# A change to a kernel

A Trainium2 kernel in raw Bass. Each change is traced through the code before it is run; then its result is given, and at the end why.

## The inputs

The reference program's inputs, by name, type and shape:

~~~text
x: float32 [6250, 256]
src: int32 [200000]
dst: int32 [200000]
L0_gnn_W: float32 [3, 256, 256]
L0_gnn_al: float32 [3, 8, 32]
L0_gnn_ar: float32 [3, 8, 32]
L0_gnn_b: float32 [3, 256]
L0_mix_Wq: float32 [256, 256]
L0_mix_Wkv: float32 [512, 256]
L0_mix_Wproj: float32 [256, 256]
L0_mix_bproj: float32 [256]
L0_ffn_gamma: float32 [256]
L0_ffn_beta: float32 [256]
L0_ffn_Wr: float32 [256, 8]
L0_ffn_br: float32 [8]
L0_ffn_W1: float32 [8, 256, 512]
L0_ffn_b1: float32 [8, 512]
L0_ffn_W2: float32 [8, 512, 256]
L0_ffn_b2: float32 [8, 256]
~~~

## The kernel

This version passes the check below. Parts that the changes do not touch are left out, as marked.

~~~python
import numpy as np
import concourse.bass as bass
from concourse import mybir
from contextlib import ExitStack
F32 = mybir.dt.float32
BF16 = mybir.dt.bfloat16
I32 = mybir.dt.int32
U32 = mybir.dt.uint32
U16 = mybir.dt.uint16
ALU = mybir.AluOpType
ACT = mybir.ActivationFunctionType
AX = mybir.AxisListType
P = 128
N = 6250
E = 200000
C = 256
H = 8
D = C // H
LAYERS = 3
NT = -(-N // P)
NP = NT * P
CH = 4
SLOT = CH * P
RING = 4
LEAST = 5
CTL = 10
BLK = P + P // D
THIRD = 21846
CELL = 64
SHIFT = (SLOT // CELL).bit_length() - 1
CELLS = 32
EP = CELLS * CELL * P
NO_NODE = 65535
BIG = 4096
EXT = C + 3 * H
MSG = H * (D + 1)
ROW = MSG + 2 * H
UV = 2 * H
PARTS = 3
EXPERTS = 8
HID = 512
HB = HID // P
SLOPE = 0.2
LEAK = 0.01
EPS = 1e-5
R_LOGIT, R_MAX, R_INDEX, R_D, R_T, R_W12, R_W = 0, 8, 16, 24, 28, 32, 40
SAFE = 60.0
LOW = -1e30
K_ID, K_IOTA, K_BASE, K_VALID, K_CELL, K_CINV, K_TRI, K_LAST, K_MASK, K_ONE, K_NODE = (
    0, P, 2 * P, 2 * P + NT + 1, 2 * P + 2 * NT + 1, 2 * P + 2 * NT + 1 + CELLS, 2 * P + 2 * NT + 1 + 2 * CELLS,
    2 * P + 3 * NT + 1 + 2 * CELLS, 2 * P + 3 * NT + 2 + 2 * CELLS, 3 * P + 3 * NT + 2 + 2 * CELLS,
    4 * P + 3 * NT + 2 + 2 * CELLS)
K_PREV = K_NODE + NT + 1
K_NEXT = K_PREV + NT
K_ALL = K_NEXT + NT
def constants():
    k = np.zeros((P, K_ALL), np.float32)
    p = np.arange(P)[:, None]
    k[:, K_ID:K_IOTA] = np.eye(P)
    k[:, K_IOTA:K_BASE] = np.arange(P)
    k[:, K_BASE:K_VALID] = P * np.arange(NT + 1)
    k[:, K_VALID:K_CELL] = p + P * np.arange(NT) < N
    cell = p * CELLS + np.arange(CELLS)
    k[:, K_CELL:K_CINV] = cell + 1
    k[:, K_CINV:K_TRI] = BIG - cell
    k[:, K_TRI:K_LAST] = p < np.arange(NT)
    k[:, K_LAST] = np.arange(P) == NT - 1
    k[:, K_MASK:K_ONE] = p // D == np.arange(P) // D
    k[:, K_ONE:K_NODE] = 1
    k[:, K_NODE:K_PREV] = p + P * np.arange(NT + 1)
    k[:, K_PREV:K_NEXT] = p == np.arange(NT) - 1
    k[:, K_NEXT:] = p == np.arange(NT) + 1
    return k
def build(nc, a, out):
    es = ExitStack()
    with es:
        def sb(name, shape, dt=F32):
            return es.enter_context(nc.sbuf_tensor(name, shape, dt))
        def sem(name):
            return es.enter_context(nc.semaphore(name))
        table = [nc.dram_tensor(f"table{l}", (NP, ROW), F32).ap() for l in range(LAYERS)]
        xnT_d = nc.dram_tensor("xnT_d", (NT, P, C), F32).ap()
        qT_d = nc.dram_tensor("qT_d", (NT, P, C), F32).ap()
        ctl_d = nc.dram_tensor("ctl_d", (NT, CTL), I32).ap()
        dst16_d = nc.dram_tensor("dst16_d", (EP,), U16).ap()
        kc = sb("kc", [P, K_ALL])
        ident, iota = kc[:, K_ID:K_IOTA], kc[:, K_IOTA:K_BASE]
        ones = kc[:, K_ONE:K_ONE + P]
        node = kc[:, K_NODE:K_PREV]
        base, valid = kc[:, K_BASE:K_VALID], kc[:, K_VALID:K_CELL]
        res = sb("res", [P, NT, C])
        wext = sb("wext", [P, LAYERS, 2, EXT])
        b_bc = sb("b_bc", [P, LAYERS, C])
        bproj = sb("bproj", [P, C])
        wqT = sb("wqT", [P, 2, C])
        wkvT = sb("wkvT", [P, 2, 2 * C])
        wpT = sb("wpT", [P, 2, C])
        w1 = sb("w1", [P, EXPERTS, 2, HID])
        w2 = sb("w2", [P, EXPERTS, HB, C])
        b1 = sb("b1", [P, EXPERTS * HB])
        b2 = sb("b2", [EXPERTS, C])
        wr = sb("wr", [P, 2, EXPERTS])
        gb = sb("gb", [P, 4])
        br = sb("br", [P, EXPERTS])
        eler = sb("eler", [P, NT, 3 * H])
        uv = sb("uv", [P, NT, UV])
        uvb = sb("uvb", [P, NT + 1, PARTS, UV], BF16)
        meta = sb("meta", [P, RING, CH, 2], I32)
        dstb = sb("dstb", [P, RING, SLOT], U16)
        iota_t = sb("iota_t", [P, P])
        gat = sb("gat", [P, RING, CH, ROW])
        dl = sb("dl", [P, CH])
        sel = sb("sel", [P, CH, P])
        selT = sb("selT", [P, SLOT], BF16)
        lg2 = sb("lg2", [P, CH, UV])
        lg = sb("lg", [P, CH, H])
        msg = sb("msg", [P, 2, CH, MSG])
        zb = sb("zb", [P, MSG], BF16)
        ctl = sb("ctl", [1, NT, CTL], I32)
        small = sb("small", [P, 512])
        ismall = sb("ismall", [P, 64], I32)
        bst = sb("bst", [P, 7, 6])
        bag = sb("bag", [P, 7, 2])
        deviate = sb("deviate", [P, 1])[:]
        warm = sb("warm", [P, 2])
        xn = sb("xn", [P, 2, C])
        xT = sb("xT", [P, 2, 2, P])
        hrow = sb("hrow", [P, 2, ROW])
        rec = sb("rec", [P, H])
        region = sb("region", [P, 3584])
        dcell = region[:, 0:CELLS * CELL].bitcast(I32).rearrange("p (a b) -> p a b", b=CELL)
        albc = region[:, 2048:2048 + LAYERS * C].rearrange("p (l c) -> p l c", c=C)
        arbc = region[:, 2816:2816 + LAYERS * C].rearrange("p (l c) -> p l c", c=C)
        d16 = msg[:, 0, :, :].rearrange("p c m -> p (c m)")[:, 0:EP // P // 2].bitcast(U16)
        hit = gat[:, :, :, :].rearrange("p a b c -> p (a b c)")
        xnTs = region[:, 0:256].rearrange("p (b n) -> p b n", b=2)
        span_flag = ismall[0:1, 8:9]
        second = msg[:, 1, :, :].rearrange("p c m -> p (c m)")
        mv = second[:, 0:2 * NT].rearrange("p (t w) -> p t w", w=2)
        rstd = second[:, 2 * NT:3 * NT]
        seg = msg[:, 0, :, :].rearrange("p c m -> p (c m)")[:, 0:H * P].rearrange("p (h n) -> p h n", h=H)
        neg = region[:, 256:768]
        epos = region[:, 768:1280]
        kq = region[:, 1280:1792]
        vx = region[:, 1792:1792 + C + 1]
        ctxk = region[:, 2060:2060 + 2 * BLK].rearrange("p (b n) -> p b n", b=2)
        ats = region[:, 2316 + 8:2572 + 8]
        qTs = region[:, 2580:2836].rearrange("p (b n) -> p b n", b=2)
        den = region[:, 2836:2844].rearrange("p (b h) -> p b h", b=2)
        att = region[:, 2844:3100]
        gT = region[:, 0:1024].rearrange("p (s b n) -> p s b n", s=2, b=HB)
        yacc = region[:, 1024:1536].rearrange("p (s c) -> p s c", s=2)
        rt = region[:, 1536:1600]
        wT = region[0:EXPERTS, 1700:1828]
        mi8 = region[:, 1830:1838].bitcast(U32)
        def by_head(x):
            return x.rearrange("p (h d) -> p h d", h=H)
        bank = [es.enter_context(nc.psum_tensor(f"bank{i}", [P, 512], F32)) for i in range(8)]
        acc = bank[0]
        uv_p = bank[2]
        y_psum = (bank[1], bank[7])
        q_psum = bank[1][:, 0:C]
        tp = hp = bank[3]
        ex_p = bank[4][:, 0:CH * H].rearrange("p (c h) -> p c h", h=H)
        first_tp, first_hp = (tp, bank[2]), (bank[4], bank[5])
        bias_p = y_psum[1][:, C:2 * C]
        x_in, k_in, w_in, d_in, late_in = map(sem, ("x_in", "k_in", "w_in", "d_in", "late_in"))
        ext_ready, var_ready, std_ready, flags_ready, flagsT_ready, slots_ready, sums_ready, ctl_ready = map(
            sem, ("ext_ready", "var_ready", "std_ready", "flags_ready", "flagsT_ready", "slots_ready", "sums_ready",
                  "ctl_ready"))
        std_taken = sem("std_taken")
        ctl_out, ctl_in, zeros_ready = sem("ctl_out"), sem("ctl_in"), sem("zeros_ready")
        ranges_ready, prev_ready, d16_ready, d16_out = map(sem, ("ranges_ready", "prev_ready", "d16_ready", "d16_out"))
        xn_ready, xn_free, xT_psum, xT_ready = map(sem, ("xn_ready", "xn_free", "xT_psum", "xT_ready"))
        xT_out = [sem("xT_out0"), sem("xT_out1")]
        h_done, hp_free = ([sem(f"{n}{l}") for l in range(LAYERS)] for n in ("h_done", "hp_free"))
        row_out = [[sem(f"row_out{l}_{b}") for b in range(2)] for l in range(LAYERS)]
        (meta_in, dst_in, meta_ready, gathered, selT_ready, uv_ready, logit_ready, ex_ready,
         msg_ready, agg_done, acc_free) = (
            [sem(f"{n}{l}") for l in range(LAYERS)] for n in (
                "meta_in", "dst_in", "meta_ready", "gathered",
                "selT_ready", "uv_ready", "logit_ready", "ex_ready", "msg_ready",
                "agg_done", "acc_free"))
        xo_ready, xoT_psum, xoT_ready = (
            [sem(f"{n}{l}") for l in range(LAYERS - 1)] for n in ("xo_ready", "xoT_psum", "xoT_ready"))
        seg_free, seg_meta, seg_rows, seg_max, seg_turned = (
            [sem(f"{n}{l}") for l in range(LAYERS)] for n in ("seg_free", "seg_meta", "seg_rows", "seg_max", "seg_turned"))
        extremes, extremesT, spread, spread_done, span_ready, uvb_ready, slot_taken, seg_taken, round_taken = map(
            sem, ("extremes", "extremesT", "spread", "spread_done", "span_ready", "uvb_ready", "slot_taken", "seg_taken", "round_taken"))
        selT_first = [sem(f"selT_first{l}") for l in range(LAYERS)]
        slot_in = [[sem(f"slot_in{l}_{r}") for r in range(RING)] for l in range(LAYERS)]
        xnT_in, mix_psum, exp_ready, kq_ready, mix_free, q_out, ctx_done, ctx_ready = map(
            sem, ("xnT_in", "mix_psum", "exp_ready", "kq_ready", "mix_free", "q_out",
                  "ctx_done", "ctx_ready"))
        qT_in, at_psum, at_ready, atT_psum, ats_ready, o_psum, o_free = map(
            sem, ("qT_in", "at_psum", "at_ready", "atT_psum", "ats_ready", "o_psum", "o_free"))
        f_var, f_std = sem("f_var"), sem("f_std")
        f_xn, f_tp, f_xT, f_lg, f_d, f_t, f_w, f_wT_p, f_wT, f_h, f_g, f_y, f_yd, f_acc = map(
            sem, ("f_xn", "f_tp", "f_xT", "f_lg", "f_d", "f_t", "f_w", "f_wT_p", "f_wT", "f_h", "f_g",
                  "f_y", "f_yd", "f_acc"))
        f_out = sem("f_out")
        ROWS = [[16 * (NT // 2 + 2), 16 * (NT // 2 + 1)]] + [[16 * (NT + 1), 0]] * (LAYERS - 1)
        LATE = 12
        AHEAD = RING
        block = es.enter_context(nc.Block())
        def tile_slots(eng, T, columns=(3, 9)):
            row = ctl[0:1, bass.ds(T, 1), columns[0]:columns[1]].rearrange("a b c -> a (b c)")
            _, values = nc.values_load_multi_w_load_instructions(row, engines=[eng.engine], min_val=0, max_val=TOTAL_MAX)
            return values
        def tile_loads(eng, T):
            row = ctl[0:1, bass.ds(T, 1), 0:5].rearrange("a b c -> a (b c)")
            _, values = nc.values_load_multi_w_load_instructions(row, engines=[eng.engine], min_val=0, max_val=EP - SLOT)
            return values
        def ring_rounds(eng):
            return eng.value_load(ctl[0:1, 0:1, 9:10].rearrange("a b c -> a (b c)"), min_val=NT // RING, max_val=TOTAL_MAX // RING)
        def exact_asked(eng, l):
            eng.wait_ge(ctl_in, 16)
            eng.wait_ge(span_ready, l + 1)
            return eng.value_load(span_flag, min_val=0, max_val=1)
        SLOTS_MAX = EP // SLOT + RING
        TOTAL_MAX = NT * SLOTS_MAX
        @block.sync
        def _(sp):
            sp.dma_start(dcell, a["dst"].rearrange("(p a b) -> p a b", p=P, b=CELL)).then_inc(d_in, 16)
            sp.dma_start(kc[:], a["consts"]).then_inc(k_in, 16)
            for l in range(LAYERS):
                sp.dma_start(wext[:, l, :, 0:C], a["W"][l].rearrange("(k p) c -> p k c", p=P)).then_inc(w_in, 16)
            sp.dma_start(albc, a["al"].rearrange("(a l) c -> a l c", a=1).to_broadcast([P, LAYERS, C])).then_inc(w_in, 16)
            sp.dma_start(arbc, a["ar"].rearrange("(a l) c -> a l c", a=1).to_broadcast([P, LAYERS, C])).then_inc(w_in, 16)
            sp.dma_start(res[:], a["x"].rearrange("(t p) c -> p t c", p=P)).then_inc(x_in, 16)
            for dst, src in ((b_bc[:], a["b"].rearrange("(a l) c -> a l c", a=1).to_broadcast([P, LAYERS, C])),
                             (bproj[:], a["bproj"].rearrange("(a c) -> a c", a=1).to_broadcast([P, C])),
                             (br[:], a["br"].rearrange("(a c) -> a c", a=1).to_broadcast([P, EXPERTS])),
                             (wqT[:], a["wqT"].rearrange("(k p) c -> p k c", p=P)),
                             (wkvT[:], a["wkvT"].rearrange("(k p) c -> p k c", p=P)),
                             (wpT[:], a["wpT"].rearrange("(k p) c -> p k c", p=P)),
                             (w1[:, :, :, :], a["W1"].rearrange("e (k p) h -> p e k h", p=P)),
                             (w2[:, :, :, :], a["W2"].rearrange("e (k p) c -> p e k c", p=P)),
                             (b1[:], a["b1"]), (b2[:], a["b2"]), (gb[:], a["gb"]),
                             (wr[:], a["Wr"].rearrange("(k p) c -> p k c", p=P))):
                sp.dma_start(dst, src).then_inc(late_in, 16)
            sp.wait_ge(d16_ready, 1)
            sp.dma_start(dst16_d.rearrange("(p e) -> p e", p=P), d16).then_inc(d16_out, 16)
            sp.wait_ge(ctl_ready, 1)
            sp.dma_start(ctl_d, ismall[0:NT, 16:16 + CTL]).then_inc(ctl_out, 16)
            sp.wait_ge(ctl_out, 16)
            sp.dma_start(ctl[:], ctl_d.rearrange("(a t) c -> a t c", a=1)).then_inc(ctl_in, 16)
            def first_store(T, b):
                sp.wait_ge(xT_ready, T + 1)
                sp.dma_start(xnT_d[bass.ds(T, 1), :, :].rearrange("a p c -> (a p) c"),
                             xT[:, b, :, :].rearrange("p a b -> p (a b)")).then_inc(xT_out[b], 16)
                sp.wait_ge(hp_free[0], T + 3)
                sp.dma_start(table[0][bass.ds(T * P, P), :], hrow[:, b, :]).then_inc(row_out[0][b], 16)
# ... lines 254 to 260 left out
                def edges_of(g, start, first):
                    return nc.s_assert_within(start + (g - first) * SLOT, 0, EP - SLOT,
                                              skip_runtime_bounds_check_because="a tile's slots end inside the padding")
# ... lines 264 to 290 left out
        def _(pool):
            pool.memset(zb[:], 0.0).then_inc(zeros_ready, 1)
            pool.memset(hrow[:], 1.0).then_inc(zeros_ready, 1)
            pool.wait_ge(ctl_in, 16)
            rounds = ring_rounds(pool)
            for l in range(LAYERS):
                def gather_row(r, c, s_done):
                    pool.indirect_dma_start(gat[:, r, c, :], None, table[l],
                                            bass.IndirectOffsetOnAxis(meta[:, r, c, 0:1].bitcast(U32), 0)
                                            ).then_inc(s_done, 16)
                def announce(r, turn):
                    pool.wait_ge(slot_in[l][r], 16 * CH * turn)
                    pool.sem_inc(gathered[l], 1)
# ... lines 304 to 327 left out
        def _(act):
            def row_copy(T, b, l, turn, psum):
                act.wait_ge(row_out[l][b], 16 * turn)
                act.wait_ge(h_done[l], T + 1)
                act.activation(by_head(hrow[:, b, 0:MSG])[:, :, 0:D], psum[:, 0:C].rearrange("p (h d) -> p h d", h=H), ACT.Copy)
                act.activation(hrow[:, b, MSG:ROW], psum[:, C:C + UV], ACT.Copy)
                act.activation(eler[:, bass.ds(T, 1), :].rearrange("p a c -> p (a c)"), psum[:, C:EXT], ACT.Copy).then_inc(hp_free[l], 1)
            for b in range(2):
# ... lines 336 to 339 left out
            def deviations(T, count, turn):
                act.wait_ge(var_ready, turn)
                act.activation(rstd[:, bass.ds(T, count)], rstd[:, bass.ds(T, count)], ACT.Sqrt).then_inc(std_ready, 1)
            deviations(0, 3, 1)
            def first_copy(T, b, turn):
                act.wait_ge(xT_out[b], 16 * turn)
                act.wait_ge(xT_psum, T + 1)
                act.activation(xT[:, b, :, :].rearrange("p a b -> p (a b)"), first_tp[b][:, 0:C], ACT.Copy).then_inc(xT_ready, 1)
            first_copy(0, 0, 1)
            def first_pair(i):
                first_copy(2 * i + 1, 1, i + 1)
                row_copy(2 * i, 0, 0, i + 1, first_hp[0])
                first_copy(2 * i + 2, 0, i + 2)
                row_copy(2 * i + 1, 1, 0, i + 1, first_hp[1])
# ... lines 354 to 360 left out
            def deviation(T):
                act.wait_ge(f_var, T + 1)
                act.activation(deviate, deviate, ACT.Sqrt).then_inc(f_std, 1)
            def gelu(T, e):
                act.wait_ge(f_h, EXPERTS * T + e + 1)
                for k in range(HB):
                    last = act.activation(gT[:, e % 2, k, :], bank[5 + e % 2][:, k * P:(k + 1) * P], ACT.Gelu,
                                          bias=b1[:, e * HB + k:e * HB + k + 1])
                last.then_inc(f_g, 1)
            def to_features(T):
                act.wait_ge(f_tp, T + 1)
                for c in range(2):
                    act.activation(xT[:, 0, c, :], tp[:, c * P:(c + 1) * P], ACT.Identity,
                                   bias=gb[:, 2 + c:3 + c], scale=gb[:, c:c + 1]).then_inc(f_xT, 1)
            def router_tanh(T):
                act.wait_ge(f_d, T + 1)
                act.activation(rt[:, R_T:R_T + 1], rt[:, R_D:R_D + 1], ACT.Tanh, scale=0.5).then_inc(f_t, 1)
            def weights_copy(T):
                act.wait_ge(f_wT_p, T + 1)
                act.activation(wT, hp[0:EXPERTS, P:2 * P], ACT.Copy).then_inc(f_wT, 1)
            def store_tile(T):
                act.wait_ge(f_acc, T + 1)
                act.wait_ge(f_out, 16 * (T + 2))
                act.dma_start(out[bass.ds(T * P, P), :], yacc[:, bass.ds(T % 2, 1), :].rearrange("p a c -> p (a c)")
                              ).then_inc(f_out, 16)
            for l in range(LAYERS):
# ... lines 387 to 392 left out
                def warm_exp():
                    act.drain()
                    act.activation(warm[:, 1:2], warm[:, 0:1], ACT.Exp)
                def weigh(n):
                    act.wait_ge(logit_ready[l], n)
                    act.activation(ex_p, lg[:], ACT.Exp).then_inc(ex_ready[l], 1)
                def turned(T):
                    act.wait_ge(xoT_psum[l], T + 1)
                    act.activation(xT[:, 0, :, :].rearrange("p a b -> p (a b)"), tp[:, 0:C], ACT.Copy).then_inc(xoT_ready[l], 1)
                def next_rows(T):
                    row_copy(T, 0, l + 1, T + 1, hp)
                    act.drain()
                    act.dma_start(table[l + 1][bass.ds(T * P, P), :], hrow[:, 0, :]).then_inc(row_out[l + 1][0], 16)
# ... lines 406 to 422 left out
                    def after(part):
                        if part == 1 and previous is not None:
                            turned(previous)
                        if part == 2:
                            if l == 0:
                                act.wait_ge(mix_psum, T + 1)
                                act.wait_ge(mix_free, T + 1)
                                act.activation(vx[:, 0:C], bank[5][:, C:2 * C], ACT.Copy)
                                act.activation(neg[:, 0:C], bank[5][:, 0:C], ACT.Relu, scale=-1.0)
                                act.activation(neg[:, C:2 * C], q_psum, ACT.Relu, scale=-1.0)
                            if previous is not None:
                                next_rows(previous)
                            if l == 0:
                                load_input((T + 1) % NT)
                                act.drain()
                                act.activation(epos, neg, ACT.Exp, scale=-1.0).then_inc(exp_ready, 1)
                            if l == 1:
                                act.wait_ge(at_psum, T + 1)
                                load_queries((T + 1) % NT)
                        if part == 3 and l == 1:
                            act.wait_ge(atT_psum, T + 1)
                            act.activation(ats, bank[7][:, 0:C], ACT.Copy).then_inc(ats_ready, 1)
                        if part == 4 and l == 0:
                            act.wait_ge(kq_ready, T + 1)
                            act.dma_start(qT_d[bass.ds(T, 1), :, :].rearrange("a p c -> (a p) c"), kq[:, C:2 * C]).then_inc(q_out, 16)
# ... lines 448 to 475 left out
                def last_tile(T, expert, following, done):
                    pairs(T, lambda part: experts(part, expert, following, done, True))
                def load_input(T):
                    act.dma_start(xnTs.rearrange("p b n -> p (b n)"),
                                  xnT_d[bass.ds(T, 1), :, :].rearrange("a p c -> (a p) c")).then_inc(xnT_in, 16)
                def load_queries(T):
                    act.dma_start(qTs.rearrange("p b n -> p (b n)"),
                                  qT_d[bass.ds(T, 1), :, :].rearrange("a p c -> (a p) c")).then_inc(qT_in, 16)
                if l == 0:
                    act.activation(warm[:, 0:1], zb[:, 0:1], ACT.Copy)
                    act.drain()
                    act.activation(warm[:, 1:2], warm[:, 0:1], ACT.Exp)
# ... lines 488 to 497 left out
                else:
# ... lines 499 to 507 left out
                    for part in range(5):
                        experts(part, NT - 2, NT - 1, NT - 3, False)
                    for part in range(5):
                        experts(part, NT - 1, None, NT - 2, False)
                    store_tile(NT - 1)
                if l == 0:
                    act.wait_ge(q_out, 16 * (NT + 1))
        @block.vector
        def _(dve):
            dve_v = nc.vector
            def res_tile(T):
                return res[:, bass.ds(T, 1), :].rearrange("p a c -> p (a c)")
# ... lines 520 to 527 left out
            NC = NT * CELLS
# ... lines 529 to 630 left out
            def stats(T, count):
                for j in range(count):
                    dve_v.bn_stats(bst[:, j, :], res_tile(T + j))
                dve.drain()
                for j in range(count):
                    dve_v.bn_aggr(bag[:, j, :], bst[:, j, :])
                dve.drain()
                dve_v.tensor_copy(mv[:, bass.ds(T, count), :], bag[:, 0:count, :])
                dve_v.tensor_scalar(rstd[:, bass.ds(T, count)], bag[:, 0:count, 1], EPS, None, ALU.add).then_inc(var_ready, 1)
            def inverse(T, count, turn):
                dve.wait_ge(std_ready, turn)
                dve.sem_inc(std_taken, 1)
                dve_v.reciprocal(rstd[:, bass.ds(T, count)], rstd[:, bass.ds(T, count)])
                dve.drain()
            def first(T, b):
                dve.wait_ge(xn_free, T + 1)
                dve_v.tensor_scalar(xn[:, b, :], res_tile(T), mv[:, bass.ds(T, 1), 0:1].rearrange("p a b -> p (a b)"),
                                    rstd[:, bass.ds(T, 1)], ALU.subtract, ALU.mult).then_inc(xn_ready, 1)
# ... lines 649 to 659 left out
            def normalise(T):
                dve.wait_ge(f_std, T + 1)
                dve_v.reciprocal(deviate, deviate)
                dve.drain()
                dve_v.tensor_scalar(xn[:, 1, :], res_tile(T), bag[:, 0, 0:1], deviate, ALU.subtract, ALU.mult).then_inc(f_xn, 1)
            def largest_two(T):
                lgt, mx, i8 = (rt[:, at:at + 8] for at in (R_LOGIT, R_MAX, R_INDEX))
                dve.wait_ge(f_lg, T + 1)
                dve_v.tensor_tensor(lgt, hp[:, 0:EXPERTS], br[:], ALU.add)
                dve.drain()
                dve_v.max(mx, lgt)
                dve.drain()
                dve_v.max_index(mi8, mx, lgt)
                dve_v.tensor_tensor(rt[:, R_D:R_D + 1], mx[:, 0:1], mx[:, 1:2], ALU.subtract).then_inc(f_d, 1)
                dve.drain()
                dve_v.tensor_copy(i8, mi8)
            def weights(T):
                i8, t, w12 = rt[:, R_INDEX:R_INDEX + 8], rt[:, R_T:R_T + 1], rt[:, R_W12:R_W12 + 2]
                wf, tmp = rt[:, R_W:R_W + EXPERTS], rt[:, R_LOGIT:R_LOGIT + EXPERTS]
                dve.wait_ge(f_t, T + 1)
                dve_v.tensor_scalar(w12[:, 0:1], t, 0.5, 0.5, ALU.mult, ALU.add)
                dve_v.tensor_scalar(w12[:, 1:2], t, -0.5, 0.5, ALU.mult, ALU.add)
                dve.drain()
                dve_v.tensor_scalar(wf, iota[:, 0:EXPERTS], i8[:, 0:1], w12[:, 0:1], ALU.is_equal, ALU.mult)
                dve_v.tensor_scalar(tmp, iota[:, 0:EXPERTS], i8[:, 1:2], w12[:, 1:2], ALU.is_equal, ALU.mult)
                dve.drain()
                dve_v.tensor_tensor(wf, wf, tmp, ALU.add).then_inc(f_w, 1)
                dve.drain()
            def out_tile(T):
                return yacc[:, bass.ds(T % 2, 1), :].rearrange("p a c -> p (a c)")
            def gather_expert(T, e):
                dve.wait_ge(f_y, EXPERTS * T + e + 1)
                if e == 0:
                    dve.wait_ge(f_out, 16 * (T + 1))
                dve_v.scalar_tensor_tensor(out_tile(T), y_psum[e % 2][:, 0:C], rt[:, R_W + e:R_W + e + 1],
                                           res_tile(T) if e == 0 else out_tile(T), ALU.mult, ALU.add).then_inc(f_yd, 1)
                dve.drain()
            def finish_tile(T):
                dve.wait_ge(f_y, EXPERTS * T + EXPERTS)
                dve_v.tensor_tensor(out_tile(T), out_tile(T), bias_p, ALU.add)
                dve.drain()
                gather_expert(T, EXPERTS - 1)
                dve.sem_inc(f_acc, 1)
# ... lines 703 to 720 left out
            def exact_maxima(l):
                dve.sem_inc(seg_free[l], 1)
                with dve.If(exact_asked(dve, l) > 0), dve.Fori(0, NT) as T:
                    shift, first, _, _, last, _ = tile_slots(dve, T)
                    dve_v.memset(seg, LOW)
                    with dve.Fori(first, last + 1) as g:
# ... lines 727 to 733 left out
                        for c in range(CH):
                            for h in range(H):
                                dve_v.scalar_tensor_tensor(seg[:, h, :], sel[:, c, :], gat[:, 0, c, MSG + h:MSG + h + 1],
                                                           seg[:, h, :], ALU.add, ALU.max)
                            dve.drain()
# ... lines 739 to 799 left out
            for l in range(LAYERS):
# ... lines 801 to 813 left out
                def selectT(g, T, done):
                    dve.wait_ge(meta_ready[l], g)
                    dve_v.tensor_scalar(selT[:], dstb[:, bass.ds(g % RING, 1), :].rearrange("p a e -> p (a e)"),
                                        node[:, bass.ds(T, 1)], None, ALU.is_equal).then_inc(done, 1)
                selectT(1, 0, selT_first[l])
                def rows_of(g):
                    return gat[:, bass.ds(g % RING, 1), :, :].rearrange("p a c w -> p (a c) w")
                def logits(T, g, n, g_next, T_next, opening=False):
                    dve.wait_ge(uv_ready[l], n)
                    dve_v.tensor_reduce(lg2[:], uv_p[:, 0:CH * PARTS * UV].rearrange("p (c k w) -> p c w k", k=PARTS, w=UV), AX.X, ALU.add)
                    dve.drain()
                    if opening:
                        dve_v.tensor_scalar(iota_t[:], iota, base[:, bass.ds(T, 1)], None, ALU.add)
                    dve.wait_ge(gathered[l], g)
                    dve_v.tensor_tensor(lg2[:], rows_of(g)[:, :, MSG:ROW], lg2[:], ALU.add)
                    dve.drain()
                    dve_v.tensor_tensor(lg[:], lg2[:, :, 0:H], lg2[:, :, H:UV], ALU.max).then_inc(logit_ready[l], 1)
                    selectT(g_next, T_next, selT_ready[l])
                def messages(g, n):
                    dve.wait_ge(ex_ready[l], n)
                    dve_v.scalar_tensor_tensor(
                        msg[:, bass.ds(n % 2, 1), :, :].rearrange("p a c (h d) -> p (a c) h d", h=H),
                        ex_p.unsqueeze(3).to_broadcast([P, CH, H, D + 1]), 1.0,
                        rows_of(g)[:, :, 0:MSG].rearrange("p c (h d) -> p c h d", h=H), ALU.min, ALU.mult)
                def select(g, n):
                    dve.wait_ge(agg_done[l], n)
                    dve_v.tensor_tensor(sel[:], iota_t[:].unsqueeze(1).to_broadcast([P, CH, P]),
                                        meta[:, bass.ds(g % RING, 1), :, 1:2].rearrange("p a c w -> p (a c) w").to_broadcast([P, CH, P]),
                                        ALU.is_equal).then_inc(msg_ready[l], 1)
                xo = xn[:, 0, :]
                def divide(T, n_next):
                    dve.wait_ge(agg_done[l], n_next)
                    dve_v.tensor_scalar(rec[:], by_head(acc[:, 0:MSG])[:, :, D], 1e-37, None, ALU.max)
                    dve.drain()
                    dve_v.reciprocal(rec[:], rec[:])
                    dve.drain()
                    dve_v.tensor_tensor(by_head(xo), by_head(acc[:, 0:MSG])[:, :, 0:D],
                                        rec[:].unsqueeze(2).to_broadcast([P, H, D]), ALU.mult).then_inc(acc_free[l], 1)
                def activate(T):
                    dve.drain()
                    dve_v.tensor_tensor(xo, xo, b_bc[:, l, :], ALU.add)
                    dve.drain()
                    if l + 1 < LAYERS:
                        dve_v.scalar_tensor_tensor(xo, xo, LEAK, xo, ALU.mult, ALU.max).then_inc(xo_ready[l], 1)
                    else:
                        dve_v.tensor_tensor(res_tile(T), res_tile(T), xo, ALU.add)
                        dve.drain()
                        dve_v.bn_stats(bst[:, 0, :], res_tile(T))
                        dve.drain()
                        dve_v.bn_aggr(bag[:, 0, :], bst[:, 0, :])
                        dve.drain()
                        dve_v.tensor_scalar(deviate, bag[:, 0, 1:2], 1.0 + EPS, EPS * EPS, ALU.mult, ALU.add).then_inc(f_var, 1)
                def pairs(T, previous, after):
                    shift, first = tile_slots(dve, T, (3, 5))
                    n_first = dve.snap(first + shift)
                    logits(T, first, n_first, first + 1, T, True)
                    messages(first, n_first)
                    end1, end2, last, g_next = tile_slots(dve, T, (5, 9))
                    if previous is not None:
                        divide(previous, n_first)
                    select(first, n_first)
                    if previous is not None:
                        activate(previous)
                    after(0)
                    for part, (begin, end) in enumerate(((first + 1, end1), (end1, end2), (end2, last))):
                        with dve.Fori(begin, end) as g:
                            n = dve.snap(g + shift)
                            logits(T, g, n, g + 1, T)
                            messages(g, n)
                            select(g, n)
                        after(1 + part)
                    n_last = dve.snap(last + shift)
                    logits(T, last, n_last, g_next, T + 1)
                    messages(last, n_last)
                    select(last, n_last)
                    after(4)
                def attend(T):
                    at_p = bank[5][:, 0:2 * BLK].rearrange("p (b n) -> p b n", b=2)
                    dve.wait_ge(at_psum, T + 1)
                    dve_v.tensor_scalar(den, at_p[:, :, P:BLK], 1e-6, None, ALU.max)
                    dve.drain()
                    dve_v.reciprocal(den, den)
                    dve.drain()
                    dve_v.tensor_tensor(att.rearrange("p (b h d) -> p b h d", b=2, d=D), at_p[:, :, 0:P].rearrange("p b (h d) -> p b h d", d=D),
                                        den.unsqueeze(3).to_broadcast([P, 2, P // D, D]), ALU.mult).then_inc(at_ready, 1)
                def attended(T):
                    dve.wait_ge(o_psum, T + 1)
                    dve_v.tensor_tensor(res_tile(T), res_tile(T), bank[6][:, 0:C], ALU.add).then_inc(o_free, 1)
                def tile(T, previous):
                    def after(part):
                        if l == 0 and part == 3:
                            dve.wait_ge(mix_free, T + 1)
                            dve.wait_ge(q_out, 16 * (T + 1))
                            dve.wait_ge(exp_ready, T + 1)
                            dve_v.tensor_copy(vx[:, C:C + 1], valid[:, bass.ds(T, 1)])
                            dve_v.scalar_tensor_tensor(kq[:, 0:C], bank[5][:, 0:C], 0.0, epos[:, 0:C], ALU.max, ALU.add)
                            dve_v.scalar_tensor_tensor(kq[:, C:2 * C], q_psum, 0.0, epos[:, C:2 * C], ALU.max, ALU.add).then_inc(kq_ready, 1)
                        if l == 1 and part == 1 and previous is not None:
                            attended(previous)
                        if l == 1 and part == 2:
                            attend(T)
                    pairs(T, previous, after)
                if l + 1 < LAYERS:
                    tile(0, None)
                    with dve.Fori(1, NT) as T:
                        tile(T, T - 1)
                    shift, _, _, _, last, _ = tile_slots(dve, NT - 1)
                    divide(NT - 1, dve.snap(last + shift + 1))
                    activate(NT - 1)
                    if l == 1:
                        attended(NT - 1)
                else:
                    dve.sem_inc(f_yd, 2)
                    def last_tile(T, expert, following, done):
                        def after(part):
                            if part == 0 and done is not None:
                                finish_tile(done)
                            experts(part, expert, following)
                        pairs(T, following, after)
                    last_tile(0, None, None, None)
                    last_tile(1, None, 0, None)
                    last_tile(2, 0, 1, None)
                    with dve.Fori(3, NT) as T:
                        last_tile(T, T - 2, T - 1, T - 3)
                    shift, _, _, _, last, _ = tile_slots(dve, NT - 1)
                    divide(NT - 1, dve.snap(last + shift + 1))
                    activate(NT - 1)
                    finish_tile(NT - 3)
                    for part in range(5):
                        experts(part, NT - 2, NT - 1)
                    finish_tile(NT - 2)
                    for part in range(5):
                        experts(part, NT - 1, None)
                    finish_tile(NT - 1)
                if l == 0:
                    dve.wait_ge(ctx_done, 1)
                    mask = kc[:, K_MASK:K_MASK + P]
                    for b in range(2):
                        dve_v.tensor_tensor(ctxk[:, b, 0:P], bank[6 + b][:, b * P:(b + 1) * P], mask, ALU.mult)
                        dve_v.tensor_scalar(ctxk[:, b, P:BLK], mask.rearrange("p (h d) -> p h d", d=D)[:, :, 0], bank[6 + b][:, C:C + 1], None, ALU.mult)
                    dve.drain()
                    dve.sem_inc(ctx_ready, 1)
        @block.tensor
        def _(pe):
            pe.wait_ge(k_in, 16)
            pe.wait_ge(flags_ready, 1)
            fl = small[:, 128:128 + 2 * NT].rearrange("p (w t) -> p w t", w=2)
            pe.matmul(tp[0:NT, 0:P], fl[:, 0, :], ident, start=True, stop=True)
            pe.matmul(tp[0:NT, P:2 * P], fl[:, 1, :], ident, start=True, stop=True).then_inc(flagsT_ready, 1)
            pe.wait_ge(ranges_ready, 1)
            pe.matmul(tp[0:NT, 258:259], kc[0:NT, K_PREV:K_PREV + NT], small[0:NT, 238:239], start=True, stop=True).then_inc(prev_ready, 1)
            pe.wait_ge(slots_ready, 1)
            held = small[0:NT, 239:242]
            pe.matmul(tp[0:NT, 260:263], kc[0:NT, K_TRI:K_TRI + NT], held, start=True, stop=True)
            pe.matmul(tp[0:NT, 263:266], ones[0:NT, 0:NT], held, start=True, stop=True)
            pe.matmul(tp[0:NT, 266:269], kc[0:NT, K_NEXT:K_NEXT + NT], held, start=True, stop=True).then_inc(sums_ready, 1)
            pe.wait_ge(ctl_ready, 1)
            pe.wait_ge(ext_ready, 1)
            pe.wait_ge(zeros_ready, 2)
            pe.sem_inc(xn_free, 2)
            def project(T, l, b, hp, s_before=None):
                pe.wait_ge(hp_free[l], T + 1)
                for k in range(2):
                    last = pe.matmul(hp[:, 0:EXT], xT[:, b, k, :], wext[:, l, k, :], start=(k == 0), stop=(k == 1))
                    if k == 0 and s_before is not None:
                        last.then_inc(s_before, 1)
                last.then_inc(h_done[l], 1)
            def turn_tile(src, s_done, tp=tp):
                pe.transpose(tp[:, 0:P], src[:, 0:P], ident)
                pe.transpose(tp[:, P:2 * P], src[:, P:C], ident).then_inc(s_done, 1)
            def first(T, b):
                pe.wait_ge(xn_ready, T + 2)
                turn_tile(xn[:, 1 - b, :], xT_psum, first_tp[1 - b])
                pe.wait_ge(xT_ready, T + 1)
                project(T, 0, b, first_hp[b], xn_free)
            pe.wait_ge(xn_ready, 1)
            turn_tile(xn[:, 0, :], xT_psum, first_tp[0])
            with pe.Fori(0, NT // 2) as i:
                first(2 * i, 0)
                first(2 * i + 1, 1)
            pe.wait_ge(xT_ready, NT)
            project(NT - 1, 0, 0, first_hp[0])
            def zeros(dst, start, stop):
                return pe.matmul(dst, zb[:, 0:P], zb[:, 0:dst.shape[1]], start=start, stop=stop)
            def turn_next(T):
                pe.wait_ge(f_xn, T + 1)
                turn_tile(xn[:, 1, :], f_tp)
            def route(T):
                pe.wait_ge(f_xT, 2 * (T + 1))
                for c in range(2):
                    last = pe.matmul(hp[:, 0:EXPERTS], xT[:, 0, c, :], wr[:, c, :], start=(c == 0), stop=(c == 1))
                last.then_inc(f_lg, 1)
            def turn_weights(T):
                pe.wait_ge(f_w, T + 1)
                pe.matmul(hp[0:EXPERTS, P:2 * P], rt[:, R_W:R_W + EXPERTS], ident, start=True, stop=True).then_inc(f_wT_p, 1)
            def up(e):
                for k in range(HB):
                    for c in range(2):
                        last = pe.matmul(bank[5 + e % 2][:, k * P:(k + 1) * P], w1[:, e, c, k * P:(k + 1) * P],
                                         xT[:, 0, c, :], start=(c == 0), stop=(c == 1))
                last.then_inc(f_h, 1)
            def down(T, e):
                pe.wait_ge(f_g, EXPERTS * T + e + 1)
                pe.wait_ge(f_yd, EXPERTS * T + e + 1)
                if e + 1 == EXPERTS:
                    pe.wait_ge(f_wT, T + 1)
                    pe.matmul(bias_p, wT, b2[:], start=True, stop=True)
                for k in range(HB):
                    last = pe.matmul(y_psum[e % 2][:, 0:C], gT[:, e % 2, k, :], w2[:, e, k, :],
                                     start=(k == 0), stop=(k == HB - 1))
                last.then_inc(f_y, 1)
            def experts(part, T, following):
                if part == 0 and T is not None:
                    route(T)
                    up(0)
                    up(1)
                    down(T, 0)
                if part in (1, 2, 3) and T is not None:
                    up(2 * part)
                    down(T, 2 * part - 1)
                    if part == 2:
                        turn_weights(T)
                    up(2 * part + 1)
                    down(T, 2 * part)
                if part == 3 and following is not None:
                    if T is not None:
                        pe.wait_ge(f_wT, T + 1)
                    turn_next(following)
                if part == 4 and T is not None:
                    down(T, 7)
            for l in range(LAYERS):
                pe.wait_ge(extremes, l + 1)
                pe.matmul(tp[0:2 * H, 0:P], small[:, 0:2 * H], ident, start=True, stop=True).then_inc(extremesT, 1)
                pe.wait_ge(spread, l + 1)
                pe.matmul(tp[:, 0:2 * H], ones[0:2 * H, :], small[0:2 * H, 32:48], start=True, stop=True).then_inc(spread_done, 1)
                def prepare(T):
                    for c in range(CH):
                        last = pe.matmul(uv_p[:, c * PARTS * UV:(c + 1) * PARTS * UV], selT[:, c * P:(c + 1) * P],
                                         uvb[:, bass.ds(T, 1), :, :].rearrange("p a k w -> p (a k w)"), start=True, stop=True)
                    last.then_inc(uv_ready[l], 1)
                def prepare_next(m, T):
                    pe.wait_ge(selT_ready[l], m)
                    prepare(T)
                with pe.If(exact_asked(pe, l) > 0), pe.Fori(0, NT) as T:
                    pe.wait_ge(seg_max[l], T + 1)
                    for h in range(H):
                        last = pe.transpose(bank[6 + h // 4][:, (h % 4) * P:(h % 4 + 1) * P], seg[:, h, :], ident)
                    last.then_inc(seg_turned[l], 1)
                pe.wait_ge(uvb_ready, l + 1)
                if l == 0:
                    pe.wait_ge(late_in, 16 * LATE)
                    pe.sem_inc(mix_free, 1)
                    for b in range(2):
                        zeros(bank[6 + b][:, 0:C + 1], True, False)
                pe.wait_ge(selT_first[l], 1)
                prepare(0)
                def aggregate(m, opens=False, closes=False):
                    pe.wait_ge(msg_ready[l], m)
                    for c in range(CH):
                        last = pe.matmul(acc[:, 0:MSG], sel[:, c, :], msg[:, bass.ds(m % 2, 1), c, :].rearrange("p a m -> p (a m)"),
                                         start=opens and c == 0, stop=closes and c + 1 == CH)
                    last.then_inc(agg_done[l], 1)
                def pairs(T, after):
                    shift, first = tile_slots(pe, T, (3, 5))
                    ahead = pe.snap(shift + AHEAD)
                    m0 = pe.snap(first + ahead)
                    prepare_next(m0, T)
                    m1, m2, m3 = (pe.snap(v + ahead) for v in tile_slots(pe, T, (5, 8)))
                    pe.wait_ge(acc_free[l], T + 1)
                    aggregate(m0, opens=True)
                    after(0)
                    for part, (begin, end) in enumerate(((m0 + 1, m1), (m1, m2), (m2, m3))):
                        with pe.Fori(begin, end) as m:
                            prepare_next(m, T)
                            aggregate(m)
                        after(1 + part)
                    prepare_next(m3, T + 1)
                    aggregate(m3, closes=True)
                    after(4)
                def turn_last(T):
                    pe.wait_ge(xo_ready[l], T + 1)
                    pe.wait_ge(hp_free[l + 1], T + 1)
                    turn_tile(xn[:, 0, :], xoT_psum[l])
                def project_last(T):
                    pe.wait_ge(xoT_ready[l], T + 1)
                    project(T, l + 1, 0, hp)
                def tile(T, previous):
                    def after(part):
                        if part == 0 and previous is not None:
                            turn_last(previous)
                        if part == 1:
                            if previous is not None:
                                project_last(previous)
                            if l == 0:
                                pe.wait_ge(xnT_in, 16 * (T + 1))
                                for c in range(2):
                                    pe.matmul(bank[5][:, :], xnTs[:, c, :], wkvT[:, c, :], start=(c == 0), stop=(c == 1))
                                for o in range(2):
                                    for c in range(2):
                                        last = pe.matmul(q_psum[:, o * P:(o + 1) * P], wqT[:, c, o * P:(o + 1) * P],
                                                         xnTs[:, c, :], start=(c == 0), stop=(c == 1))
                                last.then_inc(mix_psum, 1)
                            else:
                                pe.wait_ge(ctx_ready, 1)
                                pe.wait_ge(qT_in, 16 * (T + 1))
                                for b in range(2):
                                    last = pe.matmul(bank[5][:, b * BLK:(b + 1) * BLK], qTs[:, b, :], ctxk[:, b, :], start=True, stop=True)
                                last.then_inc(at_psum, 1)
                        if part == 4 and l == 0:
                            pe.wait_ge(kq_ready, T + 1)
                            for b in range(2):
                                last = pe.matmul(bank[6 + b][:, 0:C + 1], kq[:, b * P:(b + 1) * P], vx, start=False, stop=False)
                            last.then_inc(mix_free, 1)
                        if part == 3 and l == 1:
                            pe.wait_ge(at_ready, T + 1)
                            turn_tile(att, atT_psum, bank[7])
                        if part == 4 and l == 1:
                            pe.wait_ge(ats_ready, T + 1)
                            pe.wait_ge(o_free, T + 1)
                            for b in range(2):
                                last = pe.matmul(bank[6][:, 0:C], ats[:, b * P:(b + 1) * P], wpT[:, b, :], start=(b == 0), stop=(b == 1))
                            last.then_inc(o_psum, 1)
                    pairs(T, after)
                if l + 1 < LAYERS:
                    tile(0, None)
                    with pe.Fori(1, NT) as T:
                        tile(T, T - 1)
                    turn_last(NT - 1)
                    project_last(NT - 1)
                else:
                    def last_tile(T, expert, following):
                        pairs(T, lambda part: experts(part, expert, following))
                    last_tile(0, None, None)
                    last_tile(1, None, 0)
                    last_tile(2, 0, 1)
                    with pe.Fori(3, NT) as T:
                        last_tile(T, T - 2, T - 1)
                    for part in range(5):
                        experts(part, NT - 2, NT - 1)
                    for part in range(5):
                        experts(part, NT - 1, None)
                if l == 0:
                    zeros(bank[6][:, 0:C + 1], False, True)
                    zeros(bank[7][:, 0:C + 1], False, True).then_inc(ctx_done, 1)
def kernel(**inputs):
    import concourse.bacc as bacc
    from concourse.bass_utils import run_bass_kernel_spmd
    v = {n: np.asarray(x) for n, x in inputs.items()}
    edges = np.zeros((EP, 2), np.int32)
    edges[:, 1] = NO_NODE
    edges[:E, 0] = v["src"]
    edges[:E, 1] = v["dst"]
    x = np.zeros((NP, C), np.float32)
    x[:N] = v["x"]
    named = {
        "x": x, "edges": edges.reshape(-1), "dst": np.ascontiguousarray(edges[:, 1]), "consts": constants(),
        "W": v["L0_gnn_W"], "al": v["L0_gnn_al"].reshape(LAYERS, C), "ar": v["L0_gnn_ar"].reshape(LAYERS, C),
        "b": v["L0_gnn_b"], "wqT": v["L0_mix_Wq"].T, "wkvT": v["L0_mix_Wkv"].T, "wpT": v["L0_mix_Wproj"].T,
        "bproj": v["L0_mix_bproj"], "br": v["L0_ffn_br"], "Wr": v["L0_ffn_Wr"], "W1": v["L0_ffn_W1"],
        "b1": v["L0_ffn_b1"].reshape(EXPERTS * HB, P).T, "W2": v["L0_ffn_W2"], "b2": v["L0_ffn_b2"],
        "gb": np.concatenate([v["L0_ffn_gamma"].reshape(2, P), v["L0_ffn_beta"].reshape(2, P)]).T,
    }
    nc = bacc.Bacc("TRN2", target_bir_lowering=False, num_devices=1)
    arrays, aps = {}, {}
    for name, array in named.items():
        arrays[f"in_{name}"] = np.ascontiguousarray(array)
        aps[name] = nc.dram_tensor(f"in_{name}", array.shape, mybir.dt.from_np(array.dtype), kind="ExternalInput").ap()
    out = nc.dram_tensor("out_x", (NP, C), F32, kind="ExternalOutput").ap()
    build(nc, aps, out)
    nc.compile()
    r = run_bass_kernel_spmd(nc, [arrays], core_ids=[0])
    return r.results[0]["out_x"][:N]
~~~

## The check

Each version is built for the chip and then run in the instruction-level simulator with its race detector on. The run must end, and the outputs must be finite and agree with the reference within bounds. A version can fail by a data race, a semaphore race, a deadlock, NaN or inf, wrong values, a read of memory that it has not written, or a refusal by the build. The simulator fills memory that was never written with NaN and refuses most reads of bytes that still belong to an earlier tile.

## Change 1, to the kernel above

~~~diff
--- before.py
+++ after.py
@@ -45,6 +45,7 @@
 EPS = 1e-5
 R_LOGIT, R_MAX, R_INDEX, R_D, R_T, R_W12, R_W = 0, 8, 16, 24, 28, 32, 40
 SAFE = 60.0
+BUSY = 9
 LOW = -1e30
 K_ID, K_IOTA, K_BASE, K_VALID, K_CELL, K_CINV, K_TRI, K_LAST, K_MASK, K_ONE, K_NODE = (
     0, P, 2 * P, 2 * P + NT + 1, 2 * P + 2 * NT + 1, 2 * P + 2 * NT + 1 + CELLS, 2 * P + 2 * NT + 1 + 2 * CELLS,
@@ -1051,6 +1052,10 @@
                         last = pe.matmul(uv_p[:, c * PARTS * UV:(c + 1) * PARTS * UV], selT[:, c * P:(c + 1) * P],
                                          uvb[:, bass.ds(T, 1), :, :].rearrange("p a k w -> p (a k w)"), start=True, stop=True)
                     last.then_inc(uv_ready[l], 1)
+                def keep_busy():
+                    if l + 1 < LAYERS:
+                        for _ in range(BUSY):
+                            pe.matmul(acc[:, 0:MSG], zb[:, 0:P], zb[:, 0:MSG], start=False, stop=False)
                 def prepare_next(m, T):
                     pe.wait_ge(selT_ready[l], m)
                     prepare(T)
@@ -1085,9 +1090,11 @@
                     for part, (begin, end) in enumerate(((m0 + 1, m1), (m1, m2), (m2, m3))):
                         with pe.Fori(begin, end) as m:
                             prepare_next(m, T)
+                            keep_busy()
                             aggregate(m)
                         after(1 + part)
                     prepare_next(m3, T + 1)
+                    keep_busy()
                     aggregate(m3, closes=True)
                     after(4)
                 def turn_last(T):
~~~

### Trace

1. The diff, hunk by hunk.
   - Hunk 1 adds the Python constant `BUSY = 9`.
   - Hunk 2 adds `keep_busy()`. For l = 0 and 1 it issues nine matmuls into `acc[:, 0:MSG]` (bank 0) from `zb[:, 0:P]` and `zb[:, 0:MSG]`, with both flags false and no semaphore.
   - Hunk 3 calls it in the `Fori(begin, end)` body between `prepare_next(m, T)` and `aggregate(m)`, and again between `prepare_next(m3, T + 1)` and `aggregate(m3, closes=True)`. There is no call before `aggregate(m0, opens=True)`.

2. Shapes and legality. MSG = 8·33 = 264. `zb` is `[P, MSG]` BF16, so the moving slice of 264 columns is exactly the whole tensor and the stationary slice is 128 columns. The output is 128 × 264 fp32, 1056 bytes of a 2048-byte bank. Both operands are bf16 in SBUF and start at partition 0. The output is fp32 PSUM, so no narrow accumulation arises.

3. Does mixing bf16 matmuls into a group of fp32 ones (`sel` and `msg` are F32) break it? Each instruction has two operands of one dtype, and the accumulator is fp32 in PSUM. `zeros(bank[6 + b][:, 0:C + 1], True, False)` opens a group in bf16 that `kq` and `vx` continue in fp32, so both kinds already meet in one group. The product added is 0·0 = 0, whatever was in the bank.

4. Who writes `zb`? `pool.memset(zb[:], 0.0).then_inc(zeros_ready, 1)`, then the `hrow` memset makes the second increment. The tensor queue has `pe.wait_ge(zeros_ready, 2)` before the first projection, well before `keep_busy`. Only those two increments are printed, so value 2 needs both memsets complete. The other printed uses of `zb` are reads: `warm[:, 0:1]` from `zb[:, 0:1]` and the zero matmuls. It has its own SBUF allocation and is not a view of `region`.

5. Are the has_written bits right? In tile 0, `aggregate(m0, opens=True)` runs c = 0 with start true, over all 264 columns and 128 partitions. By the Trainium skill's PSUM page that clears the bank's bits and sets those of the columns written; c = 1..3 then add. Nine zero matmuls with start false find set bits over exactly the same columns, so they add zero. `aggregate(m0+1)` adds afterwards. A middle trip repeats this. The last call precedes `aggregate(m3, closes=True)`, so the group is still open there.

6. Could `start=True` in a neighbouring matmul clear bank 0's bits? `prepare` uses start true in `uv_p`, bank 2; the zero region covers only the bank written. The callbacks printed write banks 1, 3, 5, 6 and 7. Bank 0 is left alone.

7. Can the new writes meet a VectorE read of bank 0? The printed reader is `divide`. In tile T it handles T-1 after `agg_done[l] >= n_first`, and ends with `acc_free`. The tensor queue has `pe.wait_ge(acc_free[l], T + 1)` before `aggregate(m0)`, and every `keep_busy` of T is issued after that. The first two reads of `acc` in `divide` are ordered by drains and the same queue ahead of the increment.

8. At the tile's other end: can `divide(T)` start while a zero matmul is still writing? Its threshold needs the final `aggregate(m3)` of tile T. That increment sits on its last matmul, issued after the nine; matmuls complete in program order by the Trainium skill's TensorE page. The next tile issues no zero matmul before its own `acc_free` wait. This closes the collision question.

9. Do semaphore counts shift? `uv_ready` stays on the last `prepare` matmul and `agg_done` on the last aggregate matmul. The nine sit between them and increment nothing. They are issued before `msg_ready` is awaited, but touch neither `sel` nor `msg`. VectorE can proceed on `uv_ready` as before, so no wait cycle is added; the delay is finite.

10. Last layer: `l + 1 < LAYERS` is false for l = 2, so nothing is emitted. For l = 0 and 1 the closure is called during that iteration, so `l` is the right one. The initial credits of `msg_ready` and `acc_free` are in left-out lines, but no count changes.

11. Forecast: a pass. The riskiest access is the unsemaphored write to bank 0 before the closing aggregate. It is closed behind by `last.then_inc(agg_done[l], 1)` on a later matmul, and ahead by `pe.wait_ge(acc_free[l], T + 1)`. The values gain only zeros.

Verdict before the run: it passes the check (chance of passing: 95 in 100).

### Result

The version passed the check. It also gave the right result on a Trainium2 chip.

## Why change 1 passed

A near version failed with a data race:

~~~text
PsumBankConflict: PSUM bank conflict (core 0): DVE READ(bank2) and the earlier PE WRITE(bank2) both use PSUM bank 2, partitions 0-31, and nothing orders them: the earlier instruction is PE instruction #222 and engine DVE is only synchronized with PE instructions through #214.
Prior Instruction I-7316 :  PE Matmult out=[dt.float32@bank2_set+224:[[512, 128], [1, 264]]] in=[dt.bfloat16@zb_set:[[264, 128], [1, 264]], dt.bfloat16@zb_set:[[264, 128], [1, 128]]] start_tensor_calc=True stop_tensor_calc=True tile_size=(128, 128) tile_position=(0, 0) 
[cut]
~~~

From that version to this one:

~~~diff
--- before.py
+++ after.py
@@ -46,6 +46,5 @@
 R_LOGIT, R_MAX, R_INDEX, R_D, R_T, R_W12, R_W = 0, 8, 16, 24, 28, 32, 40
 SAFE = 60.0
-BUSY = 8
-IDLE = 224
+BUSY = 9
 LOW = -1e30
 K_ID, K_IOTA, K_BASE, K_VALID, K_CELL, K_CINV, K_TRI, K_LAST, K_MASK, K_ONE, K_NODE = (
@@ -1055,11 +1054,10 @@
                     last.then_inc(uv_ready[l], 1)
                 def keep_busy():
-                    for _ in range(BUSY):
-                        pe.matmul(uv_p[:, IDLE:IDLE + MSG], zb[:, 0:P], zb[:, 0:MSG], start=True, stop=True)
+                    if l + 1 < LAYERS:
+                        for _ in range(BUSY):
+                            pe.matmul(acc[:, 0:MSG], zb[:, 0:P], zb[:, 0:MSG], start=False, stop=False)
                 def prepare_next(m, T):
                     pe.wait_ge(selT_ready[l], m)
                     prepare(T)
-                    if l + 1 < LAYERS:
-                        keep_busy()
                 with pe.If(exact_asked(pe, l) > 0), pe.Fori(0, NT) as T:
                     pe.wait_ge(seg_max[l], T + 1)
@@ -1093,7 +1091,9 @@
                         with pe.Fori(begin, end) as m:
                             prepare_next(m, T)
+                            keep_busy()
                             aggregate(m)
                         after(1 + part)
                     prepare_next(m3, T + 1)
+                    keep_busy()
                     aggregate(m3, closes=True)
                     after(4)
~~~

The risk is an unsignalled TensorE write to a bank that VectorE reads. Here the nine matmuls go to `acc` (bank 0) with `start=False`. The printed VectorE reader of bank 0 is `divide`. Ahead of the writes stands `pe.wait_ge(acc_free[l], T + 1)`. Behind them, `aggregate` ends in `last.then_inc(agg_done[l], 1)`, and the Trainium skill's TensorE page says matmuls complete in program order. `zb` is zero, and the opening `aggregate` has already set the bits of the same 264 columns, so the sums are unchanged.

The near version put eight such matmuls into `uv_p[:, IDLE:IDLE + MSG]`, bank 2, columns 224 to 487, after `last.then_inc(uv_ready[l], 1)`. `logits` reads columns 0 to 191 of that bank after waiting for `uv_ready` alone. The columns are disjoint but the bank is shared, which the Trainium skill's PSUM page counts as a collision. The message fits: VectorE is synchronized through #214, likely the last matmul of `prepare`, and #222 is eight later, likely the last of the eight. The deciding rule, that accesses are ordered by bank and partitions, comes from the message and from that page.

The trace in hindsight. The forecast was right. Steps 7 and 8 decided it, with step 5 for the values. Step 7 is false in "The first two reads of `acc` in `divide` are ordered by drains and the same queue ahead of the increment": `divide` reads `acc` only twice, one read stands ahead, and the second is the instruction that carries `.then_inc(acc_free[l], 1)`. The conclusion holds. Step 8's claim that the threshold needs the final `aggregate(m3)` rests on an initial `agg_done` credit in left-out lines; the result supports it. Step 9 says the matmuls follow `uv_ready` but does not draw the contrast with bank 2, where that same position raced. The pass also settles the mixed bf16 and fp32 group of step 3.

To carry over. When filler matmuls are added, check every reader and writer of the target PSUM bank on another engine, at any columns, and find a later increment, on a TensorE matmul or drain, that this reader or writer waits for and an earlier wait that holds the filler back. If the filler joins an open accumulation group, check also that its bits are set and that it adds zero.
